# Ordering of the sorted-row reloads in the attention phase, and placement of the Pool work in the expert phase

A Trainium2 kernel in raw Bass, reviewed for correctness before it was run.

## The reference

~~~python
import numpy as np
import jax
import jax.numpy as jnp
def _softmax(x, axis=-1):
    return jax.nn.softmax(x, axis=axis)
def _gelu(x):
    return jax.nn.gelu(x, approximate=True)
def _silu(x):
    return jax.nn.silu(x)
def _sigmoid(x):
    return jax.nn.sigmoid(x)
def _layernorm(x, axis=-1, eps=1e-05):
    m = jnp.mean(x, axis=axis, keepdims=True)
    v = jnp.var(x, axis=axis, keepdims=True)
    return (x - m) / jnp.sqrt(v + eps)
def _scatter_add(tgt, idx, src, axis=0):
    return tgt.at[idx].add(src)
def _segment_sum(src, seg, n):
    return jax.ops.segment_sum(src, seg, n)
kernel_name = 'mk_audio_tower_d1_tok_audfeat256_r4_84e5c6'
def setup_inputs(seed: int=0):
    np.random.seed(seed)
    _w = jnp.asarray
    def _rec_inputs():
        import jax
        import jax.numpy as jnp
        _rk = jax.random.key(seed)
        x = -0.000113617 + 0.99993 * jax.random.normal(jax.random.fold_in(_rk, 1), (32, 256, 64), jnp.float32)
        return x
    x = _rec_inputs()
    def _L0_tok_setup():
        import jax, jax.numpy as jnp
        import numpy as np
        RATIO = 0.8
        key = jax.random.key(seed)
        k1, k2 = jax.random.split(key)
        B, N, D = (16, 5000, 64)
        x = jax.random.normal(k1, (B, N, D), dtype=jnp.float32)
        w = jax.random.normal(k2, (D,), dtype=jnp.float32) * (1.0 / np.sqrt(D))
        b = jnp.zeros((1,), dtype=jnp.float32)
        return {'x': x, 'w': w, 'b': b}
    _L0_tok_all = _L0_tok_setup()
    _L0_tok_in = {k: v for k, v in _L0_tok_all.items() if k in ('w', 'b')}
    del _L0_tok_all
    def _L0_attn_setup():
        import jax, jax.numpy as jnp
        import numpy as np
        import math
        B, S, D = (4, 1024, 64)
        key = jax.random.key(seed)
        ks = jax.random.split(key, 9)
        s = 1.0 / math.sqrt(D)
        return {'src': jax.random.normal(ks[0], (B, S, D), dtype=jnp.float32), 'Wq': jax.random.normal(ks[1], (D, D), dtype=jnp.float32) * s, 'bq': jax.random.normal(ks[2], (D,), dtype=jnp.float32) * s, 'Wk': jax.random.normal(ks[3], (D, D), dtype=jnp.float32) * s, 'bk': jax.random.normal(ks[4], (D,), dtype=jnp.float32) * s, 'Wv': jax.random.normal(ks[5], (D, D), dtype=jnp.float32) * s, 'bv': jax.random.normal(ks[6], (D,), dtype=jnp.float32) * s, 'Wo': jax.random.normal(ks[7], (D, D), dtype=jnp.float32) * s, 'bo': jax.random.normal(ks[8], (D,), dtype=jnp.float32) * s}
    _L0_attn_all = _L0_attn_setup()
    _L0_attn_in = {k: v for k, v in _L0_attn_all.items() if k in ('Wq', 'bq', 'Wk', 'bk', 'Wv', 'bv', 'Wo', 'bo')}
    del _L0_attn_all
    def _L0_ffn_setup():
        import jax, jax.numpy as jnp
        import numpy as np
        E = 8
        K = 2
        D = 64
        H = 128
        DOUT = 64
        EPS = 1e-05
        key = jax.random.key(seed)
        ks = jax.random.split(key, 9)
        s = 0.02
        return {'x': jax.random.normal(ks[0], (4, 2048, D), jnp.float32), 'gamma': 1.0 + 0.05 * jax.random.normal(ks[1], (D,), jnp.float32), 'beta': 0.05 * jax.random.normal(ks[2], (D,), jnp.float32), 'Wr': 0.01 * jax.random.normal(ks[3], (D, E), jnp.float32), 'br': jnp.zeros((E,), jnp.float32), 'W1': s * jax.random.normal(ks[4], (E, D, H), jnp.float32), 'b1': s * jax.random.normal(ks[5], (E, H), jnp.float32), 'W2': s * jax.random.normal(ks[6], (E, H, DOUT), jnp.float32), 'b2': s * jax.random.normal(ks[7], (E, DOUT), jnp.float32)}
    _L0_ffn_all = _L0_ffn_setup()
    _L0_ffn_in = {k: v for k, v in _L0_ffn_all.items() if k in ('gamma', 'beta', 'Wr', 'br', 'W1', 'b1', 'W2', 'b2')}
    del _L0_ffn_all
    return {'x': x, 'L0_tok_w': _L0_tok_in['w'], 'L0_tok_b': _L0_tok_in['b'], 'L0_attn_Wq': _L0_attn_in['Wq'], 'L0_attn_bq': _L0_attn_in['bq'], 'L0_attn_Wk': _L0_attn_in['Wk'], 'L0_attn_bk': _L0_attn_in['bk'], 'L0_attn_Wv': _L0_attn_in['Wv'], 'L0_attn_bv': _L0_attn_in['bv'], 'L0_attn_Wo': _L0_attn_in['Wo'], 'L0_attn_bo': _L0_attn_in['bo'], 'L0_ffn_gamma': _L0_ffn_in['gamma'], 'L0_ffn_beta': _L0_ffn_in['beta'], 'L0_ffn_Wr': _L0_ffn_in['Wr'], 'L0_ffn_br': _L0_ffn_in['br'], 'L0_ffn_W1': _L0_ffn_in['W1'], 'L0_ffn_b1': _L0_ffn_in['b1'], 'L0_ffn_W2': _L0_ffn_in['W2'], 'L0_ffn_b2': _L0_ffn_in['b2']}
def reference(x, L0_tok_w, L0_tok_b, L0_attn_Wq, L0_attn_bq, L0_attn_Wk, L0_attn_bk, L0_attn_Wv, L0_attn_bv, L0_attn_Wo, L0_attn_bo, L0_ffn_gamma, L0_ffn_beta, L0_ffn_Wr, L0_ffn_br, L0_ffn_W1, L0_ffn_b1, L0_ffn_W2, L0_ffn_b2):
    import jax
    import jax.numpy as jnp
    def _L0_tok_ref(x, w, b):
        import jax, jax.numpy as jnp
        import numpy as np
        RATIO = 0.8
        B, N, D = x.shape
        scores = jnp.einsum('bnd,d->bn', x, w) + b[0]
        k = max(1, int(N * RATIO))
        top_scores, top_indices = jax.lax.top_k(scores, k)
        gate = jax.nn.sigmoid(top_scores)[..., None]
        selected = jnp.take_along_axis(x, top_indices[..., None], axis=1)
        return selected * gate
    def _L0_attn_ref(src, Wq, bq, Wk, bk, Wv, bv, Wo, bo):
        import jax, jax.numpy as jnp
        import numpy as np
        import math
        B, S, D = (4, 1024, 64)
        q = src @ Wq.T + bq
        k = src @ Wk.T + bk
        v = src @ Wv.T + bv
        row_mask = (q[:, :, 0] != 0) & (k[:, :, 0] != 0)
        mask = row_mask[:, :, None]
        scale = 1.0 / math.sqrt(D)
        scores = jnp.einsum('bid,bjd->bij', q, k) * scale
        scores = jnp.where(mask, scores, jnp.float32(-1000000000.0))
        prob = jax.nn.softmax(scores, axis=-1)
        prob = jnp.where(mask, prob, 0.0)
        out = jnp.einsum('bij,bjd->bid', prob, v)
        return out @ Wo.T + bo
    def _L0_ffn_ref(x, gamma, beta, Wr, br, W1, b1, W2, b2):
        import jax, jax.numpy as jnp
        import numpy as np
        E = 8
        K = 2
        D = 64
        H = 128
        DOUT = 64
        EPS = 1e-05
        mu = jnp.mean(x, axis=-1, keepdims=True)
        var = jnp.mean(jnp.square(x - mu), axis=-1, keepdims=True)
        xn = (x - mu) * jax.lax.rsqrt(var + EPS) * gamma + beta
        logits = jnp.einsum('bsd,de->bse', xn, Wr) + br
        top_vals, top_idx = jax.lax.top_k(logits, K)
        w = jax.nn.softmax(top_vals, axis=-1)
        w_full = jnp.einsum('bsk,bske->bse', w, jax.nn.one_hot(top_idx, E, dtype=w.dtype))
        y = jnp.zeros(x.shape[:-1] + (DOUT,), x.dtype)
        for e in range(E):
            h = jax.nn.gelu(jnp.einsum('bsd,dh->bsh', xn, W1[e]) + b1[e], approximate=False)
            y_e = jnp.einsum('bsh,hd->bsd', h, W2[e]) + b2[e]
            y = y + y_e * w_full[..., e, None]
        return y
    h = _L0_tok_ref(x, L0_tok_w, L0_tok_b)
    h = h + _L0_attn_ref(_layernorm(h, axis=-1), L0_attn_Wq, L0_attn_bq, L0_attn_Wk, L0_attn_bk, L0_attn_Wv, L0_attn_bv, L0_attn_Wo, L0_attn_bo)
    h = h + _L0_ffn_ref(_layernorm(h, axis=-1), L0_ffn_gamma, L0_ffn_beta, L0_ffn_Wr, L0_ffn_br, L0_ffn_W1, L0_ffn_b1, L0_ffn_W2, L0_ffn_b2)
    return h
_drawn_inputs = setup_inputs
def setup_inputs(seed=0):
    import zlib
    import numpy as np
    out = dict(_drawn_inputs(seed))
    spreads = {'L0_ffn_br': (0.0, 0.1)}
    factors = {'L0_attn_bk': 8.0,
     'L0_ffn_gamma': 8.0,
     'L0_ffn_beta': 8.0,
     'L0_ffn_Wr': 3.774,
     'L0_ffn_W1': 2.903,
     'L0_ffn_b1': 8.0,
     'L0_ffn_W2': 2.864,
     'L0_ffn_b2': 2.745}
    for name, (base, spread) in spreads.items():
        noise = np.random.default_rng([zlib.crc32(name.encode()), seed]).standard_normal(out[name].shape)
        drawn = base * np.exp(spread * noise) if base else spread * noise
        out[name] = jnp.asarray(drawn.astype(out[name].dtype))
    for name, factor in factors.items():
        out[name] = (out[name] * factor).astype(out[name].dtype)
    return out
~~~

## The kernel before

This version failed with a semaphore race:

~~~text
SemaphoreRace: DVE (I-4347) waits for semaphore $124 h0_in0 >= 16, which can be met by SP (I-87) (incremented it to 16) and also by SP (I-114) (incremented it to 32): on hardware the wait may pass after either.
~~~

Parts that the change does not touch are left out, as marked.

~~~python
import concourse.bass as bass
from concourse import mybir
from concourse.alu_op_type import AluOpType as ALU
from contextlib import ExitStack
def audio_tower_kernel(
    nc: bass.Bass,
    x: bass.AP,
    tok_w: bass.AP,
    tok_b: bass.AP,
    Wq: bass.AP,
    bq: bass.AP,
    Wk: bass.AP,
    bk: bass.AP,
    Wv: bass.AP,
    bv: bass.AP,
    Wo: bass.AP,
    bo: bass.AP,
    gamma: bass.AP,
    beta: bass.AP,
    Wr: bass.AP,
    br: bass.AP,
    W1: bass.AP,
# ... lines 23 to 26 left out
):
# ... lines 28 to 31 left out
    ACT = mybir.ActivationFunctionType
    AX = mybir.AxisListType
    B, N, D = x.shape
    S = out.shape[1]
    P = 128
    T = N // P
    R = 2
    Q = S // R
    NE, HID = W1.shape[0], W1.shape[2]
    PAIRS = B // 2
    UNITS = PAIRS // 2
    TT = 2 * T
    G = 2 * R
    C = 2 * S
    VX = D + 2
    SCALE = float(D) ** -0.5
    EPS = 1e-5
    x_tiles = x.rearrange("b (t p) d -> p (b t) d", p=P)
    h_sorted = nc.dram_tensor("h_sorted", (B * N, D), fp32).ap()
# ... lines 51 to 53 left out
    with ctx:
        def sb(name, shape, dt=fp32):
            return ctx.enter_context(nc.sbuf_tensor(name, shape, dt))
        def sem(name):
            return ctx.enter_context(nc.semaphore(name))
# ... lines 59 to 63 left out
        row_index = sb("row_index", [P, B * T])
        neg_half = sb("neg_half", [P, 2 * G])
        falling = sb("falling", [Q, NE])
        w_bc = sb("w_bc", [P, D])
# ... lines 68 to 100 left out
        X = sb("X", [P, B * T, D])
# ... lines 102 to 131 left out
        E = [sb(f"E{i}", [Q, G, S]) for i in range(2)]
        den = [sb(f"den{i}", [Q, G]) for i in range(2)]
        ET = [sb(f"ET{i}", [Q, R * S]) for i in range(2)]
        OT = sb("OT", [P, S])
# ... lines 136 to 139 left out
        TU = 2 * G
# ... lines 141 to 144 left out
        usqsum = sb("usqsum", [Q, TU])
        uvar = sb("uvar", [Q, TU])
        urstd = sb("urstd", [Q, TU])
        uz = sb("uz", [Q, TU, D])
        usplit = sb("usplit", [Q, TU, 2, D], fp32r)
# ... lines 150 to 167 left out
        mix1 = sb("mix1", [Q, TU, NE])
        mix2 = sb("mix2", [Q, TU, NE])
        mix = sb("mix", [Q, TU, NE])
        msplit = sb("msplit", [Q, G, 2, 2, NE], fp32r)
        mT = [sb(f"mT{i}", [P, C], fp32r) for i in range(2)]
        hid = [[sb(f"hid{i}_{c}", [HID, C]) for c in range(2)] for i in range(2)]
        mb = [sb(f"mb{i}", [P, C]) for i in range(2)]
        ye = [sb(f"ye{i}", [P, C]) for i in range(2)]
        acc = [sb(f"acc{i}", [P, C]) for i in range(2)]
        y = [sb(f"y{i}", [Q, 2, G, D]) for i in range(2)]
        PS = [ctx.enter_context(nc.psum_tensor(f"PS{i}", [P, 512], fp32)) for i in range(8)]
        srow = PS[0]
        zT_ps, csum_ps = PS[1][:, 0:C], PS[1][:, C:C + TT]
        qk_ps = PS[2][:, 0:C]
        v_ps = PS[3][0:Q, 0:G * VX]
        S_ps = [PS[4], PS[5]]
        ET_ps = [PS[6], PS[7]]
        OT_ps = PS[6][:, 0:S]
        back_ps = PS[7][0:Q, 0:R * P]
        hid_ps = [[PS[0], PS[1]], [PS[2], PS[3]]]
        y_ps = [PS[4], PS[5]]
        mb_ps = PS[6]
        aux_ps = PS[7]
        x_in = [sem(f"x_in{i}") for i in range(4)]
        cst_in, attn_in, ffn_in, w1_in = sem("cst_in"), sem("attn_in"), sem("ffn_in"), sem("w1_in")
        N_CST, N_ATTN, N_FFN, N_W1 = 3, 12, 12, 2
        pool_prep, pool_cst, pe_prep, act_prep, dve_prep = (
            sem("pool_prep"), sem("pool_cst"), sem("pe_prep"), sem("act_prep"), sem("dve_prep"))
        PRE = 13
        pre = sem("pre")
        expneg_ok, sq_ok, rstd_ok, zhi_ok = sem("expneg_ok"), sem("sq_ok"), sem("rstd_ok"), sem("zhi_ok")
        srow_ok = sem("srow_ok")
        CMP = TT
        cmp_ok = sem("cmp_ok")
        csum_ok = sem("csum_ok")
        RANK = 3 + TT
        ranked = sem("ranked")
        scattered = [sem(f"scattered{i}") for i in range(2)]
        h0_in = [sem(f"h0_in{i}") for i in range(2)]
        hb_ok = sem("hb_ok")
        gathered, zT_ok = sem("gathered"), sem("zT_ok")
        qkv_ok, qk_ok, k0_ok, v_ok = sem("qkv_ok"), sem("qk_ok"), sem("k0_ok"), sem("v_ok")
        S_ok, max_ok, exp_ok = sem("S_ok"), sem("max_ok"), sem("exp_ok")
        MAX = 3
        ETp_ok, ET_ok, OTp_ok, OT_ok, back_ok = (
            sem("ETp_ok"), sem("ET_ok"), sem("OTp_ok"), sem("OT_ok"), sem("back_ok"))
        FIN = 5
        h1_ok = sem("h1_ok")
        LN = 7
        ln, usq_ok, urstd_ok, uhi_ok = sem("ln"), sem("usq_ok"), sem("urstd_ok"), sem("uhi_ok")
        uTp_ok, uT_ok = sem("uTp_ok"), sem("uT_ok")
        lgTp_ok, lgT_ok, lgp_ok = sem("lgTp_ok"), sem("lgT_ok"), sem("lgp_ok")
        TOP = 20
        top, tanh_ok = sem("top"), sem("tanh_ok")
        mTp_ok, mT_ok = sem("mTp_ok"), sem("mT_ok")
        mbp_ok, mb_ok = sem("mbp_ok"), sem("mb_ok")
        hidp_ok, hid_ok, yp_ok, ye_ok, acc_ok = (
            sem("hidp_ok"), sem("hid_ok"), sem("yp_ok"), sem("ye_ok"), sem("acc_ok"))
        backB_ok, y_ok = sem("backB_ok"), sem("y_ok")
        stored = [sem(f"stored{i}") for i in range(2)]
        block = ctx.enter_context(nc.Block())
        def item(half, j, lag, count):
            m = half + (j - lag) // 2
            n = 2 * half + (j - lag)
            if isinstance(half, int) and not 0 <= n < count:
                return None
            return n, m, (j - lag) % 2
        A_LAG, B_LAG = 4, 3
        def run_a(eng, step):
            for s in range(A_LAG):
                step(s // 2, s % 2)
            with eng.Fori(A_LAG // 2, PAIRS // 2) as half:
                step(half, 0)
                step(half, 1)
            for s in range(PAIRS, PAIRS + A_LAG):
                step(s // 2, s % 2)
        def run_b(eng, step):
            for s in range(B_LAG + 1):
                step(s // 2, s % 2)
            with eng.Fori((B_LAG + 1) // 2, UNITS // 2) as half:
                step(half, 0)
                step(half, 1)
            for s in range(UNITS, UNITS + B_LAG):
                step(s // 2, s % 2)
        def first(n, k=1):
            return isinstance(n, int) and n < k
        @block.sync
        def _(sp):
            cuts = [0, 1, 2, 4, PAIRS]
            sp.dma_start(X[:, 0:TT, :], x_tiles[:, 0:TT, :]).then_inc(x_in[0], 16)
            sp.dma_start(w_bc[:, :], tok_w.partition_broadcast(P)).then_inc(cst_in, 16)
            sp.dma_start(b_col[:, :], tok_b.partition_broadcast(P)).then_inc(cst_in, 16)
            sp.dma_start(bo_bc[:, :], bo.partition_broadcast(P)).then_inc(cst_in, 16)
            for i in (1, 2):
                a, b = TT * cuts[i], TT * cuts[i + 1]
                sp.dma_start(X[:, a:b, :], x_tiles[:, a:b, :]).then_inc(x_in[i], 16)
            for i in range(2):
                sp.dma_start(wqk_nat[:, i, :], Wq).then_inc(attn_in, 16)
                sp.dma_start(wqk_nat[:, 2 + i, :], Wk).then_inc(attn_in, 16)
                sp.dma_start(wv_nat[:, i, :], Wv).then_inc(attn_in, 16)
            sp.dma_start(wo_nat[:, :], Wo).then_inc(attn_in, 16)
            sp.dma_start(bqk_col[0:D, :], bq.unsqueeze(1)).then_inc(attn_in, 16)
            sp.dma_start(bqk_col[D:P, :], bk.unsqueeze(1)).then_inc(attn_in, 16)
            sp.dma_start(bv_col[:, :], bv.unsqueeze(1)).then_inc(attn_in, 16)
            sp.dma_start(vbias[:, D:D + 1], bq[0:1].partition_broadcast(Q)).then_inc(attn_in, 16)
            sp.dma_start(vbias[:, D + 1:VX], bk[0:1].partition_broadcast(Q)).then_inc(attn_in, 16)
            a, b = TT * cuts[3], TT * cuts[4]
            sp.dma_start(X[:, a:b, :], x_tiles[:, a:b, :]).then_inc(x_in[3], 16)
            for i in range(2):
                rows = slice(i * D, (i + 1) * D)
                sp.dma_start(gamma_col[rows, :], gamma.unsqueeze(1)).then_inc(ffn_in, 16)
                sp.dma_start(wr_raw[rows, 0, :], Wr).then_inc(ffn_in, 16)
                sp.dma_start(wr_raw[rows, 1, :], Wr).then_inc(ffn_in, 16)
                sp.dma_start(br_col[i * NE:(i + 1) * NE, :], br.unsqueeze(1)).then_inc(ffn_in, 16)
                sp.dma_start(b2_nat[:, i * D:(i + 1) * D], b2).then_inc(ffn_in, 16)
                sp.dma_start(w1_raw[rows, :, :], W1.rearrange("e d h -> d e h")).then_inc(w1_in, 16)
            sp.dma_start(beta_col[:, :], beta.unsqueeze(1)).then_inc(ffn_in, 16)
            sp.dma_start(b1_nat[:, :], b1).then_inc(ffn_in, 16)
            sp.dma_start(w2_sb[:, :, :], W2.rearrange("e h d -> h e d")).then_inc(w1_in, 16)
            def step_a(half, j):
                it = item(half, j, 2, PAIRS)
                if it:
                    n, m, i = it
                    sp.wait_ge(scattered[i], 16 * TT * (m + 1))
                    sp.dma_start(H1[:, bass.ds(n, 1), :].rearrange("p a (b f) -> p (a b) f", b=2),
                                 h_rows[:, bass.ds(2 * n, 2), :]).then_inc(h0_in[i], 16)
            run_a(sp, step_a)
            def step_b(half, j):
                it = item(half, j, 3, UNITS)
                if it:
                    n, m, i = it
                    sp.wait_ge(y_ok, n + 1)
                    sp.dma_start(out_rows[:, bass.ds(4 * n, 4), :],
                                 y[i][:, :, :, :].rearrange("p c (b r) d -> p (c b) (r d)", r=R))\
                        .then_inc(stored[i], 16)
            run_b(sp, step_b)
            for i in range(2):
                sp.wait_ge(stored[i], 16 * (UNITS // 2))
        @block.gpsimd
        def _(pool):
            pool.memset(ident[:, :], 0.0).then_inc(pool_prep, 1)
            pool.memset(later[:, :], 1.0).then_inc(pool_prep, 1)
            pool.memset(ones_bf[:, :], 1.0).then_inc(pool_prep, 1)
            pool.memset(neg_half[:, :], -0.5).then_inc(pool_prep, 1)
            pool.wait_ge(pool_prep, 4)
            pool.affine_select(out=ident[:, :], in_=ident[:, :], compare_op=ALU.not_equal, fill=1.0,
                               base=0, pattern=[[-1, P]], channel_multiplier=1).then_inc(pool_prep, 1)
            pool.affine_select(out=later[:, :], in_=later[:, :], compare_op=ALU.is_gt, fill=0.0,
                               base=0, pattern=[[1, T * P]], channel_multiplier=-1).then_inc(pool_prep, 1)
            pool.iota(position[:, :], pattern=[[1, R], [R, Q]], base=0, channel_multiplier=0,
                      allow_small_or_imprecise_dtypes=True).then_inc(pool_prep, 1)
            pool.iota(index[:, :], pattern=[[0, 2], [P, T]], base=0, channel_multiplier=1,
                      allow_small_or_imprecise_dtypes=True).then_inc(pool_prep, 1)
            pool.iota(row_index[:, :], pattern=[[N, B], [P, T]], base=0, channel_multiplier=1,
                      allow_small_or_imprecise_dtypes=True).then_inc(pool_prep, 1)
            pool.iota(falling[:, :], pattern=[[-1, NE]], base=NE, channel_multiplier=0,
                      allow_small_or_imprecise_dtypes=True).then_inc(pool_prep, 1)
            for i in range(2):
                pool.memset(k0[i][:, :], 0.0).then_inc(pool_prep, 1)
                pool.memset(mT[i][:, :].bitcast(fp32), 0.0).then_inc(pool_prep, 1)
            pool.memset(wr_hi[:, :, :].bitcast(fp32), 0.0).then_inc(pool_prep, 1)
            pool.memset(wr_lo[:, :, :].bitcast(fp32), 0.0).then_inc(pool_prep, 1)
            pool.memset(pick[:, :, :, :], 0.0).then_inc(pool_prep, 1)
            pool.wait_ge(pool_prep, POOL_PREP - 2)
            for part in range(2):
                pool.affine_select(out=pick[:, :, :, :], in_=pick[:, :, :, :], compare_op=ALU.not_equal,
                                   fill=1.0, base=-2 * NE * part, pattern=[[-1, NE], [-NE, 2], [0, D]],
                                   channel_multiplier=1).then_inc(pool_prep, 1)
                pool.wait_ge(pool_prep, POOL_PREP - 1 + part)
            pool.wait_ge(cst_in, 16 * N_CST)
            def step_a(half, j):
                send = item(half, j, 1, PAIRS)
                if send:
                    pool.wait_ge(ranked, RANK * send[0] + 3)
                    pool.wait_ge(hb_ok, send[0] + 1)
                it = item(half, j, 0, PAIRS)
                if it:
                    n, m, i = it
                    pool.wait_ge(pre, PRE * n + 6)
                    if not first(n, 2):
                        pool.wait_ge(scattered[i], 16 * TT * m)
                    pool.tensor_tensor(hb[i][:, :, :], h[i][:, :, :], bo_bc[:, None, :].to_broadcast([P, TT, D]),
                                       ALU.add).then_inc(hb_ok, 1)
                    pool.wait_ge(pre, PRE * n + 11)
                    pool.tensor_tensor(rstd[:, :], hvar[:, :], neg_half[:, 0:TT], ALU.pow).then_inc(rstd_ok, 1)
                if send:
                    n, m, i = send
                    for t in range(TT):
                        pool.indirect_dma_start(
                            out=h_sorted[:, :],
                            out_offset=bass.IndirectOffsetOnAxis(ap=row_of[i][:, t:t + 1], axis=0),
                            in_=hb[i][:, t, :], in_offset=None).then_inc(scattered[i], 16)
            run_a(pool, step_a)
            def step_b(half, j):
                it = item(half, j, 0, UNITS)
                if it:
                    n, m, i = it
                    pool.wait_ge(ln, LN * n + 5)
                    pool.tensor_tensor(urstd[:, :], uvar[:, :], neg_half[0:Q, 0:TU], ALU.pow).then_inc(urstd_ok, 1)
                it = item(half, j, 2, UNITS)
                if it:
                    n, m, i = it
                    for e in range(1, NE):
                        pool.wait_ge(ye_ok, NE * n + e + 1)
                        if e > 1:
                            pool.wait_ge(acc_ok, (NE - 1) * n + e - 1)
                        pool.tensor_tensor(acc[i][:, :], acc[i][:, :], ye[e % 2][:, :], ALU.add)\
                            .then_inc(acc_ok, 1)
            run_b(pool, step_b)
        @block.scalar
        def _(act):
            act.wait_ge(pe_prep, 1)
            act.activation(wqk_hi[:, :], PS[0][:, 0:2 * D], ACT.Copy).then_inc(act_prep, 1)
            act.activation(woT[:, :], PS[1][0:D, 0:D], ACT.Copy).then_inc(act_prep, 1)
            act.wait_ge(pe_prep, 2)
            act.activation(wvx_hi[:, 0:D], PS[2][:, 0:D], ACT.Copy).then_inc(act_prep, 1)
            act.activation(wvx_hi[:, D:VX], PS[0][:, 0:D + 1:D], ACT.Copy).then_inc(act_prep, 1)
            act.activation(vbias[:, 0:D], PS[2][0:Q, D:2 * D], ACT.Copy).then_inc(act_prep, 1)
            act.wait_ge(dve_prep, 5)
            act.activation(w1_hi[:, :, :], w1_g[:, :, :], ACT.Copy).then_inc(act_prep, 1)
            act.wait_ge(pool_prep, POOL_PREP)
            for c in range(2):
                act.activation(wr_hi[:, c, NE * c:NE * (c + 1)], wr_g[:, :], ACT.Copy).then_inc(act_prep, 1)
            act.activation(spread[:, :, :], pick[:, :, :, :].rearrange("p e c d -> p e (c d)"), ACT.Copy)\
                .then_inc(act_prep, 1)
            def step_a(half, j):
                it = item(half, j, 4, PAIRS)
                if it:
                    n, m, i = it
                    for b in range(2):
                        act.wait_ge(ETp_ok, 2 * n + b + 1)
                        if not first(n):
                            act.wait_ge(OTp_ok, n)
                        act.activation(ET[b][:, :], ET_ps[b][0:Q, 0:R * S], ACT.Copy).then_inc(ET_ok, 1)
                it = item(half, j, 0, PAIRS)
                if it:
                    n, m, i = it
                    act.wait_ge(pre, PRE * n + 3)
                    act.activation(expneg[:, :], score[i][:, :], ACT.Exp, scale=-1.0).then_inc(expneg_ok, 1)
                it = item(half, j, 2, PAIRS)
                if it:
                    n, m, i = it
                    act.wait_ge(gathered, n + 1)
                    if not first(n, 2):
                        act.wait_ge(qkv_ok, n - 1)
                    act.activation(zT[i][:, :], zT_ps, ACT.Copy).then_inc(zT_ok, 1)
                it = item(half, j, 3, PAIRS)
                if it:
                    n, m, i = it
                    act.wait_ge(max_ok, MAX * (n + 1))
                    if not first(n, 2):
                        act.wait_ge(ETp_ok, 2 * (n - 1))
                        act.wait_ge(h1_ok, FIN * (n - 1))
                    for g in range(G):
                        last = act.activation(E[i][:, g, :], S_ps[g // R][0:Q, (g % R) * S:(g % R + 1) * S],
                                              ACT.Exp, bias=nmax[i][:, g:g + 1], scale=SCALE,
                                              accum_out=den[i][:, g:g + 1])
                    last.then_inc(exp_ok, 1)
                it = item(half, j, 0, PAIRS)
                if it:
                    n, m, i = it
                    act.wait_ge(pre, PRE * n + 9)
                    act.activation(sq[:, :, :], hc[:, :, :], ACT.Square).then_inc(sq_ok, 1)
                it = item(half, j, 2, PAIRS)
                if it:
                    n, m, i = it
                    act.wait_ge(qkv_ok, n + 1)
                    if not first(n, 2):
                        act.wait_ge(S_ok, 2 * (n - 1))
                        act.wait_ge(k0_ok, n - 1)
                    act.activation(qk[i][:, :], qk_ps, ACT.Identity, bias=bqk_col[:, 0:1]).then_inc(qk_ok, 1)
                it = item(half, j, 4, PAIRS)
                if it:
                    n, m, i = it
                    act.wait_ge(OTp_ok, n + 1)
                    if not first(n):
                        act.wait_ge(back_ok, n)
                    act.activation(OT[:, :], OT_ps, ACT.Copy).then_inc(OT_ok, 1)
                it = item(half, j, 0, PAIRS)
                if it:
                    n, m, i = it
                    act.wait_ge(pre, PRE * n + 12)
                    if not first(n, 2):
                        act.wait_ge(gathered, n - 1)
                    act.activation(zsplit[i][:, :, 0, :], z[:, :, :], ACT.Copy).then_inc(zhi_ok, 1)
            run_a(act, step_a)
            def ln_act(it):
                n, m, i = it
                act.wait_ge(ln, LN * n + 3)
                act.activation(usq[:, :, :], uc[:, :, :], ACT.Square).then_inc(usq_ok, 1)
                act.wait_ge(ln, LN * n + 6)
                if not first(n):
                    act.wait_ge(uTp_ok, 2 * n)
                act.activation(usplit[:, :, 0, :], uz[:, :, :], ACT.Copy).then_inc(uhi_ok, 1)
            def step_b(half, j):
                nxt, prep, main = (item(half, j, lag, UNITS) for lag in range(3))
                for e in range(NE):
                    if main:
                        n, m, i = main
                        k = NE * n + e
                        act.wait_ge(mbp_ok, k + 1)
                        if not first(n) or e >= 2:
                            act.wait_ge(ye_ok, k - 1)
                        act.activation(mb[e % 2][:, :], mb_ps[:, 0:C], ACT.Copy).then_inc(mb_ok, 1)
                        for c in range(2):
                            act.wait_ge(hidp_ok, 2 * k + c + 1)
                            if not first(n) or e >= 2:
                                act.wait_ge(yp_ok, k - 1)
                            act.activation(hid[e % 2][c][:, :], hid_ps[e % 2][c][:, 0:C], ACT.Gelu,
                                           bias=b1_eff[:, e:e + 1]).then_inc(hid_ok, 1)
                    if prep and e < 2:
                        n, m, i = prep
                        act.wait_ge(uTp_ok, 2 * n + e + 1)
                        act.activation(uT[i][e][:, :], aux_ps[:, 0:C], ACT.Copy).then_inc(uT_ok, 1)
                    if prep and e == 3:
                        n, m, i = prep
                        act.wait_ge(lgTp_ok, n + 1)
                        act.activation(lgT[:, :], aux_ps[0:2 * NE, 0:C], ACT.Identity,
                                       bias=br_eff[:, 0:1]).then_inc(lgT_ok, 1)
                    if prep and e == 5:
                        n, m, i = prep
                        act.wait_ge(top, TOP * n + 12)
                        act.activation(tanh[:, :], gap[:, :], ACT.Tanh, scale=0.5).then_inc(tanh_ok, 1)
                    if nxt and e == 6:
                        ln_act(nxt)
                    if prep and e == 7:
                        n, m, i = prep
                        act.wait_ge(mTp_ok, n + 1)
                        act.activation(mT[i][0:4 * NE, :], aux_ps[0:4 * NE, 0:C], ACT.Copy).then_inc(mT_ok, 1)
            run_b(act, step_b)
        @block.tensor
        def _(pe):
            pe.wait_ge(pool_prep, 5)
            pe.wait_ge(attn_in, 16 * N_ATTN)
            pe.transpose(PS[0][:, 0:D], wqk_nat[:, 0:2, :].rearrange("o c d -> o (c d)"), ident[0:D, 0:D])
            pe.transpose(PS[0][:, D:2 * D], wqk_nat[:, 2:4, :].rearrange("o c d -> o (c d)"), ident[0:D, 0:D])
            pe.transpose(PS[1][0:D, 0:D], wo_nat[:, :], ident[0:D, 0:D]).then_inc(pe_prep, 1)
            pe.wait_ge(act_prep, 2)
            pe.matmul(PS[2][:, 0:D], wv_nat[:, :, :].rearrange("o c d -> o (c d)"), woT[:, :], start=True, stop=True)
            pe.matmul(PS[2][0:Q, D:2 * D], bv_col[:, 0:1].to_broadcast([D, Q]), woT[:, :],
                      start=True, stop=True).then_inc(pe_prep, 1)
            pe.wait_ge(ffn_in, 16 * N_FFN)
            pe.wait_ge(w1_in, 16 * (N_W1 + 1))
            for e in range(NE):
                pe.matmul(PS[3][:, e:e + 1], w1_raw[0:D, e, :], beta_col[:, :], start=True, stop=True)
            pe.matmul(PS[3][0:2 * NE, 32:33], wr_raw[0:D, :, :].rearrange("d c e -> d (c e)"), beta_col[:, :],
                      start=True, stop=True)
            pe.transpose(PS[3][:, NE:2 * NE], b1_nat[:, :], ident[0:NE, 0:NE])
            pe.transpose(PS[3][:, 2 * NE:3 * NE], b2_nat[:, :], ident[0:NE, 0:NE]).then_inc(pe_prep, 1)
            pe.wait_ge(act_prep, 5)
            pe.wait_ge(dve_prep, DVE_PREP_PSUM)
            def step_a(half, j):
                it = item(half, j, 1, PAIRS)
                if it:
                    n, m, i = it
                    pe.wait_ge(pre, PRE * n + 3)
                    if not first(n):
                        pe.wait_ge(cmp_ok, CMP * n)
                    for t in range(TT):
                        last = pe.transpose(srow[:, t * P:(t + 1) * P],
                                            score[i][:, t:t + 1].to_broadcast([P, P]), ident[:, :])
                    last.then_inc(srow_ok, 1)
                it = item(half, j, 4, PAIRS)
                if it:
                    n, m, i = it
                    pe.wait_ge(exp_ok, n + 1)
                    if not first(n):
                        pe.wait_ge(OT_ok, n)
                    for b in range(2):
                        if b == 1 and not first(n):
                            pe.wait_ge(h1_ok, FIN * n)
                        for kt in range(R):
                            for qt in range(R):
                                last = pe.transpose(ET_ps[b][0:Q, kt * S + qt * Q:kt * S + (qt + 1) * Q],
                                                    E[i][:, R * b + qt, kt * Q:(kt + 1) * Q], ident[0:Q, 0:Q])
                        last.then_inc(ETp_ok, 1)
                it = item(half, j, 3, PAIRS)
                if it:
                    n, m, i = it
                    pe.wait_ge(qk_ok, n + 1)
                    pe.wait_ge(k0_ok, n + 1)
                    if not first(n):
                        pe.wait_ge(exp_ok, n)
                    for b in range(2):
# ... lines 552 to 555 left out
                        last.then_inc(S_ok, 1)
                it = item(half, j, 2, PAIRS)
                if it:
                    n, m, i = it
# ... lines 560 to 569 left out
                    last.then_inc(gathered, 1)
                it = item(half, j, 4, PAIRS)
                if it:
                    n, m, i = it
# ... lines 574 to 579 left out
                    last.then_inc(OTp_ok, 1)
                it = item(half, j, 1, PAIRS)
                if it:
                    n, m, i = it
# ... lines 584 to 593 left out
                    last.then_inc(csum_ok, 1)
                it = item(half, j, 2, PAIRS)
                if it:
                    n, m, i = it
# ... lines 598 to 607 left out
                    last.then_inc(qkv_ok, 1)
                it = item(half, j, 4, PAIRS)
                if it:
                    n, m, i = it
# ... lines 612 to 620 left out
            def step_b(half, j):
                prep, main, fin = (item(half, j, lag, UNITS) for lag in range(1, 4))
                for e in range(NE + 1):
                    if main and e < NE:
                        n, m, i = main
                        k = NE * n + e
                        if e == 0:
# ... lines 628 to 634 left out
                        for w in (w1_hi, w1_lo):
                            for c in range(2):
                                last = pe.matmul(hid_ps[e % 2][c][:, 0:C], w[:, e, :], uT[i][c][:, :],
                                                 start=(w is w1_hi), stop=(w is w1_lo))
                                if w is w1_lo:
                                    last.then_inc(hidp_ok, 1)
                    if main and e >= 1:
                        n, m, i = main
                        f = e - 1
                        k = NE * n + f
# ... lines 645 to 650 left out
                        last.then_inc(yp_ok, 1)
                    if prep and e < 2:
                        n, m, i = prep
                        if e == 0:
                            pe.wait_ge(ln, LN * (n + 1))
                            if not first(n):
                                pe.wait_ge(mT_ok, n)
# ... lines 658 to 663 left out
                        last.then_inc(uTp_ok, 1)
                    if fin and e == 2:
                        n, m, i = fin
                        pe.wait_ge(acc_ok, (NE - 1) * (n + 1))
# ... lines 668 to 672 left out
                        last.then_inc(backB_ok, 1)
                    if prep and e == 3:
                        n, m, i = prep
                        pe.wait_ge(uT_ok, 2 * (n + 1))
                        if fin:
                            pe.wait_ge(y_ok, fin[0] + 1)
                        for w in (wr_hi, wr_lo):
                            for c in range(2):
                                last = pe.matmul(aux_ps[0:2 * NE, 0:C], w[:, c, :], uT[i][c][:, :],
                                                 start=(w is wr_hi and c == 0), stop=(w is wr_lo and c == 1))
                        last.then_inc(lgTp_ok, 1)
                    if prep and e == 4:
                        n, m, i = prep
                        pe.wait_ge(lgT_ok, n + 1)
# ... lines 687 to 690 left out
                        last.then_inc(lgp_ok, 1)
                    if prep and e == 7:
                        n, m, i = prep
                        pe.wait_ge(top, TOP * (n + 1))
# ... lines 695 to 702 left out
        def _(dve):
# ... lines 704 to 726 left out
            def pre_score(it):
                n, m, i = it
                if isinstance(n, int) and n < 3:
                    dve.wait_ge(x_in[n], 16)
                Xn = X[:, bass.ds(TT * n, TT), :]
# ... lines 732 to 823 left out
            def residual(it):
# ... lines 825 to 841 left out
                dve.wait_ge(h1_ok, FIN * n + 4)
                dve.wait_ge(h0_in[i], 16 * (m + 1))
                H1n = H1[:, bass.ds(n, 1), :].rearrange("p a f -> p (a f)")
                dve.tensor_tensor(H1n, attn[:, :, :, :].rearrange("p b r d -> p (b r d)"), H1n, ALU.add)\
                    .then_inc(h1_ok, 1)
            def step_a(half, j):
                if isinstance(half, int) and half == A_LAG // 2 - 1 and j == 1:
                    dve.wait_ge(x_in[3], 16)
                order = [(compare, 1), (pre_score, 0), (row_max, 3), (pre_gate, 0), (make_onehot, 1),
                         (pre_var, 0), (kv_out, 2), (residual, 4), (pre_z, 0)]
                for stage, lag in order:
                    it = item(half, j, lag, PAIRS)
                    if it:
                        stage(it)
            dve.wait_ge(pool_prep, POOL_PREP)
            run_a(dve, step_a)
            def norm(it, part):
                n, m, i = it
                rows = H1[:, bass.ds(2 * n, 2), :].rearrange("p c (g d) -> p (c g) d", d=D)
                if part == 0:
                    dve.tensor_reduce(usum[:, :], rows, AX.X, ALU.add).then_inc(ln, 1)
                    dve.wait_ge(ln, LN * n + 1)
                    dve.tensor_scalar(umean[:, :], usum[:, :], 1.0 / D, None, ALU.mult).then_inc(ln, 1)
                    dve.wait_ge(ln, LN * n + 2)
                    dve.tensor_tensor(uc[:, :, :], rows, umean[:, :, None].to_broadcast([Q, TU, D]), ALU.subtract)\
                        .then_inc(ln, 1)
                if part == 1:
                    dve.wait_ge(usq_ok, n + 1)
                    dve.tensor_reduce(usqsum[:, :], usq[:, :, :], AX.X, ALU.add).then_inc(ln, 1)
                    dve.wait_ge(ln, LN * n + 4)
                    dve.tensor_scalar(uvar[:, :], usqsum[:, :], (1.0 + EPS) / D, EPS * EPS, ALU.mult, ALU.add)\
                        .then_inc(ln, 1)
                if part == 2:
                    dve.wait_ge(urstd_ok, n + 1)
                    dve.tensor_tensor(uz[:, :, :], uc[:, :, :], urstd[:, :, None].to_broadcast([Q, TU, D]),
                                      ALU.mult).then_inc(ln, 1)
                    dve.wait_ge(uhi_ok, n + 1)
                    dve.tensor_tensor(usplit[:, :, 1, :], uz[:, :, :], usplit[:, :, 0, :], ALU.subtract)\
                        .then_inc(ln, 1)
            def first_top(k0_, n, src, top_, is_, pr_, pm_, sel_):
                def bc(a):
# ... lines 883 to 943 left out
            def step_b(half, j):
                nxt, prep, main, fin = (item(half, j, lag, UNITS) for lag in range(4))
                for e in range(NE):
                    if main:
                        n, m, i = main
                        k = NE * n + e
                        dve.wait_ge(yp_ok, k + 1)
# ... lines 951 to 957 left out
                        dve.scalar_tensor_tensor(out=dst[:, :], in0=y_ps[e % 2][:, 0:C], scalar=b2_col[:, e:e + 1],
                                                 in1=mb[e % 2][:, :], op0=ALU.add, op1=ALU.mult).then_inc(ye_ok, 1)
                    if prep and e == 4:
                        route(prep, 0)
                    if prep and e == 5:
                        route(prep, 1)
                    if nxt and e == 6:
                        norm(nxt, 0)
                        norm(nxt, 1)
                        norm(nxt, 2)
                    if fin and e == 1:
                        n, m, i = fin
                        dve.wait_ge(backB_ok, n + 1)
# ... lines 971 to 978 left out
POOL_PREP = 10 + 4 + 3 + 2
ACT_PREP = 9
DVE_PREP_PSUM = 9
DVE_PREP = 12
_INS = ['x', 'L0_tok_w', 'L0_tok_b', 'L0_attn_Wq', 'L0_attn_bq', 'L0_attn_Wk', 'L0_attn_bk', 'L0_attn_Wv',
        'L0_attn_bv', 'L0_attn_Wo', 'L0_attn_bo', 'L0_ffn_gamma', 'L0_ffn_beta', 'L0_ffn_Wr', 'L0_ffn_br',
        'L0_ffn_W1', 'L0_ffn_b1', 'L0_ffn_W2', 'L0_ffn_b2']
KEPT = 0.8
def kernel(**inputs):
# ... lines 988 to 993 left out
    for name in _INS:
        a = _np.ascontiguousarray(inputs[name])
        arrays[f"in_{name}"] = a
        args.append(nc.dram_tensor(f"in_{name}", a.shape, _mybir.dt.from_np(a.dtype), kind="ExternalInput").ap())
    b, n, d = inputs['x'].shape
    args.append(nc.dram_tensor("out_0", (b, max(1, int(n * KEPT)), d), _mybir.dt.float32, kind="ExternalOutput").ap())
# ... lines 1000 to 1003 left out
~~~

## The change

The reload of sorted rows uses one semaphore per parity, `h0_in[i]`. The change lets Pool start the scatter of a pair only after the reload of the previous pair of that parity has landed, so two reloads on one semaphore are never in flight together. In the expert phase, the reciprocal square root for the next unit moves into Pool's expert loop, after the accumulation of expert 6. That matches the point in DVE's loop where the normalisation runs.

~~~diff
--- before.py
+++ after.py
@@ -339,8 +339,10 @@
                 send = item(half, j, 1, PAIRS)
                 if send:
                     pool.wait_ge(ranked, RANK * send[0] + 3)
                     pool.wait_ge(hb_ok, send[0] + 1)
+                    if not first(send[0], 2):
+                        pool.wait_ge(h0_in[send[2]], 16 * send[1])
                 it = item(half, j, 0, PAIRS)
                 if it:
                     n, m, i = it
                     pool.wait_ge(pre, PRE * n + 6)
@@ -358,22 +360,21 @@
                             out_offset=bass.IndirectOffsetOnAxis(ap=row_of[i][:, t:t + 1], axis=0),
                             in_=hb[i][:, t, :], in_offset=None).then_inc(scattered[i], 16)
             run_a(pool, step_a)
             def step_b(half, j):
-                it = item(half, j, 0, UNITS)
-                if it:
-                    n, m, i = it
-                    pool.wait_ge(ln, LN * n + 5)
-                    pool.tensor_tensor(urstd[:, :], uvar[:, :], neg_half[0:Q, 0:TU], ALU.pow).then_inc(urstd_ok, 1)
-                it = item(half, j, 2, UNITS)
-                if it:
-                    n, m, i = it
-                    for e in range(1, NE):
+                norm_, main = item(half, j, 0, UNITS), item(half, j, 2, UNITS)
+                for e in range(1, NE):
+                    if main:
+                        n, m, i = main
                         pool.wait_ge(ye_ok, NE * n + e + 1)
                         if e > 1:
                             pool.wait_ge(acc_ok, (NE - 1) * n + e - 1)
                         pool.tensor_tensor(acc[i][:, :], acc[i][:, :], ye[e % 2][:, :], ALU.add)\
                             .then_inc(acc_ok, 1)
+                    if norm_ and e == 6:
+                        pool.wait_ge(ln, LN * norm_[0] + 5)
+                        pool.tensor_tensor(urstd[:, :], uvar[:, :], neg_half[0:Q, 0:TU], ALU.pow)\
+                            .then_inc(urstd_ok, 1)
             run_b(pool, step_b)
         @block.scalar
         def _(act):
             act.wait_ge(pe_prep, 1)
~~~

## The check

The check is the build for the chip, then a run in the instruction-level simulator with its race detector on. The run must end, and the outputs must be finite and agree with the reference within bounds. The ways it can end:

A. it passes
B. a data race: two accesses to the same memory (SBUF, PSUM or DRAM) that nothing orders, a PSUM bank conflict among them
C. a semaphore race: a wait that different increments can meet, or an increment or clear that is not ordered with a wait and can change what the wait sees
D. deadlock or hang: instructions wait on each other for ever, whether the build finds the cycle, the simulator stops, or the run times out
E. NaN or inf turns up in an output or on the way
F. wrong values: finite, but they differ from the reference by more than the check allows
G. a read of memory that was never written or still holds another tile's data, or an access out of bounds
H. the build refuses the kernel: no space, an operand or instruction that the hardware rules do not allow, or a check of the builder such as low-precision accumulation
I. the chip stops the program with an error

## The review, before the run

Sizes: B=32, PAIRS=16, UNITS=8, T=2, TT=4, S=204, Q=102, NE=8.

**h0_in, the reported fault.** SP increments it by DMA; DVE's `residual` waits for `16 * (m + 1)`. Before the change, SP could issue the load of pair 2 while pair 0's load was in flight. The Trainium skill's DMA page says that with two DMAs in flight on one semaphore, completions of the later one can fill the earlier one's count.

The new chain runs as follows:
- Load n-2 completes, and Pool passes `pool.wait_ge(h0_in[send[2]], 16 * send[1])`.
- Pool then issues scatter n, and SP passes `scattered[i] >= 16 * TT * (m + 1)`.
- Only then does SP issue load n.

So the increment to 32 happens after the increment to 16 has finished. DVE's wait for 16 may still run after the count is 32. That is harmless, because 32 implies that pair 0 landed. A checker that demanded the second increment follow the DVE wait itself would object. Run-ahead counters such as `pre` already break that stricter rule without being reported.

**Counts.** For pair 2, m=1, so the wait is 16, after one load of that parity. For pair 15 (half=8, j=0, lag 1), m=7 and i=1, so the wait is 112, after loads 1, 3, ..., 13. Pairs 0 and 1 skip the wait. Inside `Fori`, `first` is false and the send index starts at 3.

**Deadlock in phase A.** At step s, Pool waits for load s-3. That load needs only scatter s-3, which Pool issued in step s-2, and SP's earlier loads. SP waits on nothing else in this phase. DVE's `pre_z` needs `rstd_ok` from the same Pool step, but load s-3 does not depend on DVE's step s. There is no cycle.

**scattered.** Pool already waits `16 * TT * m` before it refills `hb[i]`. SP's wait for one batch now also precedes the next batch of that parity.

**Phase B, Pool.** In the old order Pool blocked first on `ln >= LN*n + 5`, which DVE produces at e==6. Recycling two `ye` buffers needs Pool's adds well before that point, so the old order would very likely have stuck.

In the new order Pool finishes the adds for e=1..6 and then waits for `ln`:
- DVE at e=6 issues `ye_ok` first, then `norm(nxt, 0)` and `norm(nxt, 1)`.
- ACT enters `ln_act(nxt)` after its own e=6 work.
- PE can produce `yp` for e=6 in its e=7 pass, using `hid_ok` values ACT has already given.
- DVE's `norm(nxt, 2)` receives `urstd_ok`, and everyone goes on to e=7.

Steps 0 and 1 have no `main`, and e==6 is still reached. In steps 8 to 10 `norm_` is None on Pool, as `nxt` is on DVE and ACT. There are eight urstd increments and eight waits.

**urstd, uvar.** Rewriting `urstd` waits on a later `ln` than its last read. DVE rewrites `uvar` only after `urstd_ok`.

**acc, ye.** Pool waits for `ye_ok` at `NE * n + e + 1`, and for its own previous add when e > 1. Unit n+2 rewrites `acc[i]` one step after DVE waited for `backB_ok` of unit n. In the shown code `hid` and `mb` reuse is covered by `yp_ok, k - 1` and `ye_ok, k - 1`.

**PSUM from A to B.** PE's first phase-B write waits for `ln`. DVE gives that only after residual 15, which depends on ACT's last reads of those banks.

**Numerics and shapes.** The change leaves them alone. `uvar` matches the two stacked layernorms, v(1+eps)+eps².

**Least trust.** The earlier run stopped in the first residual, so its report says nothing about phase B. The omitted DVE lines that guard `ye[e % 2]` matter most. Experts 7 and 1 of adjacent units use the same odd buffer, so the wait at e=1 must be `(NE-1)*n`. The `stored` wait before `y[i]` is also out of view.

Chances: A 0.63, B 0.09, C 0.07, D 0.08, E 0.01, F 0.08, G 0.01, H 0.02, I 0.01.

Forecast: A

## The result

The version passed the check.

## Why

**h0_in, the semaphore in the report.** The earlier report names two SP increments of `h0_in0`, to 16 and to 32, either of which could meet DVE's wait for 16. That wait is `dve.wait_ge(h0_in[i], 16 * (m + 1))` with m=0 and i=0, so it belongs to pair 0, and the loads are those of pairs 0 and 2. Nothing made load 2 wait for load 0.

The change adds `pool.wait_ge(h0_in[send[2]], 16 * send[1])` before the scatter. The order for pair 2 is now:
- load 0 lands and the count reaches 16;
- Pool passes its wait and later issues scatter 2;
- SP passes `sp.wait_ge(scattered[i], 16 * TT * (m + 1))` and issues load 2.

Two loads on one `h0_in[i]` are therefore never in flight together. The Trainium skill's DMA page gives the reason: with two in flight, completions of the later one can fill the earlier one's count.

DVE's wait is still not ordered before the increment to 32. Scatter 2 belongs to Pool's step 3 and residual 0 to DVE's step 4. The pass shows that the check accepts this; a count of 32 now implies that load 0 landed.

**Counts and deadlock in phase A.** At step s Pool sends pair s-1 and waits for load s-3. That load needs scatter s-3, which Pool issued in step s-2. The last send is pair 15, with m=7 and i=1; it waits for 112, which is the loads 1, 3, ..., 13. Writing `16 * (send[1] + 1)` would have closed a cycle, because Pool would wait for load n before issuing scatter n, while SP waits for scatter n before issuing load n (not run).

**scattered.** The four DMAs of a batch share a semaphore, but the waits on it ask for whole batches of 64. `pool.wait_ge(scattered[i], 16 * TT * m)` keeps the batches of one parity apart.

**Pool in phase B.** DVE signals `ye_ok` for e=6 and then runs `norm(nxt, 0)`, `norm(nxt, 1)` and `norm(nxt, 2)`. Pool adds e=6, waits for `LN * norm_[0] + 5`, and raises `urstd_ok`, which the last norm part needs. Both engines then reach e=7.

Putting the block at e == 7 would have hung (not run). Pool's add of e=7 waits for a `ye_ok` that DVE issues after the norm, while DVE, inside the norm, waits for `urstd_ok`.

In the old order, Pool stood at the `ln` wait before any add of the unit. DVE must pass experts 1 to 6 through two `ye` buffers before it reaches that norm. If the omitted lines make DVE wait for `acc_ok` before it reuses `ye`, this is a cycle from step 2, the first step with both a norm and a main unit. No run of the old order in phase B is shown: the earlier report concerns residual 0.

**urstd and uvar.** Each `urstd` write waits for an `ln` count that DVE reaches only after its last read of `urstd`. DVE rewrites `uvar` in the next norm, after `urstd_ok`.

**What the evidence does not settle.** The two hunks came together. The report explains the first. For the second, no run shows whether the old order hung or raced, and DVE's lines guarding `ye`, `acc` and `y` are left out. The pass covers them without showing which line does the work.

## On a chip

The Trainium skill's ScalarE page says that the chip evaluates activation functions by piecewise cubics that are not exact in fp32. Nothing shown says whether the simulator models the Gelu, Exp and Tanh tables, so the agreement on a chip remains open. No run on a chip is shown.

## The review in hindsight

The forecast was right. The deciding step was the chain from load n-2 through Pool's wait and scatter n to load n, followed by the remark that DVE's wait may still run when the count is 32 and that this is harmless. That separated ordering the increments among themselves from ordering them against the wait, and the pass agrees. Working out pair 15's wait as 112 and finding load s-3 independent of DVE's step s closed the deadlock question for phase A.

One supporting argument was weak: "Run-ahead counters such as `pre` already break that stricter rule without being reported." The increments of `pre` are in omitted lines, and their consumers wait on work from DVE, whose queue is in order, whereas `h0_in` is raised by DMAs. A closer witness was in the printed code. `scattered[i]` is also raised by DMAs, in the earlier version its batches were kept apart by Pool's own wait and not by SP's wait, and the report on that version did not name it.

The phase B argument was sound, and it said openly that the guards on `ye` were out of view.

## What to carry to other kernels

When a wait asks for the count of some of the DMAs on a semaphore, check that any further DMA on it is issued only after an engine on the path to the issue has seen that full count. In this run the race detector accepted that order even though the original waiter might run later. Check separately that the later DMA does not overwrite what that waiter still has to read; here each load has its own slice of `H1`. When such a wait is added, trace what the awaited DMA itself needs, and confirm that none of it depends on work that the waiting engine issues after the wait.
